# A change to a kernel

A Trainium2 kernel in raw Bass. Each change is traced through the code before it is run; then its result is given, and at the end why.

## The inputs

From the reference program:

~~~python
kernel_name = 'mk_conv_attn_hybrid_d2_conv_nchw256_bb8e4e'
~~~

The reference program's inputs, by name, type and shape:

~~~text
x: float32 [8, 256, 64, 64]
L0_conv_W_reduce: float32 [64, 256]
L0_conv_W_proj: float32 [256, 64]
L1_attn_W_qkv: float32 [256, 384]
L1_attn_W_out: float32 [128, 256]
L1_attn_b_out: float32 [256]
L1_ffn_gate_w: float32 [256, 8]
L1_ffn_gate_b: float32 [8]
L1_ffn_w1: float32 [8, 256, 1024]
L1_ffn_b1: float32 [8, 1024]
L1_ffn_w2: float32 [8, 1024, 256]
L1_ffn_b2: float32 [8, 256]
~~~

## The kernel

This version passes the check below. Parts that the changes do not touch are left out, as marked.

~~~python
import concourse.bass as bass
from concourse import mybir
from concourse.alu_op_type import AluOpType as ALU
from contextlib import ExitStack
import math
F32 = mybir.dt.float32
F32R = mybir.dt.float32r
I32 = mybir.dt.int32
U32 = mybir.dt.uint32
ACT = mybir.ActivationFunctionType
AX = mybir.AxisListType.X
P = 128
C = 256
HALVES = C // P
R = 64
W = 64
WIN = 7
HD = 128
DH = 32
NE = 8
FF = 1024
FB = FF // P
TILES = 32
GRP = 4
GC = GRP * P
GROUPS = TILES // GRP
PAIRS = TILES // 2
HALO = 3 * W
EROW = 640
ROW = 260
# ... lines 31 to 36 stand in the diff
    tokens = nb * TILES * P
    cap = max(1, math.ceil(1.25 * tokens / NE))
    ntile = -(-(tokens + NE * (STILE - 1)) // STILE)
# ... lines 40 to 70 left out
def build(nc, s, x, w_reduce, w_proj, w_qkv, w_out, b_out, gate_w, gate_b, w1, b1, w2, b2, konst, band, out):
    NB, NT, CP, CAP = s["nb"], s["ntile"], s["cp"], s["cap"]
# ... lines 73 to 75 left out
    with ctx:
        def sem(name):
            return ctx.enter_context(nc.semaphore(name))
        rows = nc.dram_tensor("routed_rows", (s["rows"], ROW), F32).ap()
        primer = nc.dram_tensor("primer", (6, 16), F32).ap()
        toks = nc.dram_tensor("token_rows", (s["tokens"], C), F32).ap()
        def sb(name, shape, dt=F32, to=None):
            return (to or ctx).enter_context(nc.sbuf_tensor(name, shape, dt))
        primed = sb("primed", [1, 16])
        KON = sb("KON", [P, K_N])
        WR = sb("WR", [P, HALVES, R])
        WRr = sb("WRr", [R, C])
        WP = sb("WP", [R, C])
        WPr = sb("WPr", [P, HALVES, R])
        WQ = sb("WQ", [P, HALVES, HD])
# ... lines 91 to 97 stand in the diff
        B1R = sb("B1R", [NE * FB, P])
        B1T = sb("B1T", [P, NE * FB])
        ONES = sb("ONES", [P, P])
# ... lines 101 to 111 left out
        def sa(name, shape, dt=F32):
            return sb(name, shape, dt, ctx_a)
        XB = sa("XB", [P, 2, HALVES, GC])
        TT = sa("TT", [P, 2, TILES, ROW])
        FT = sa("FT", [P, TILES + 4, R + 1])
        FN = sa("FN", [P, 2, GRP, R])
# ... lines 118 to 120 left out
        CR = sa("CR", [P, 2, 2 * (R + 1)])
        CT = sa("CT", [R, 2, 2 * P])
# ... lines 123 to 129 left out
        LN = sa("LN", [P, 6, TILES])
        NMR = sa("NMR", [P, TILES])
        XN = sa("XN", [P, 2, GRP, C])
        XT = sa("XT", [P, 2, HALVES, GC])
        KC = sa("KC", [HD, TILES * P])
        KE = sa("KE", [HD, 2, GC])
        KT = sa("KT", [P, 2, GC])
        KMX = sa("KMX", [HD, GROUPS])
        KNM = sa("KNM", [HD, 1])
        KSUM = sa("KSUM", [HD, GROUPS])
        KDEN = sa("KDEN", [HD, 1])
# ... lines 141 to 148 stand in the diff
        OH = sa("OH", [P, TILES, NE])
        MX = sa("MX", [P, TILES])
        SC = sa("SC", [P, NE * (TILES + 1)])
        SO = sa("SO", [P, NE * (TILES + 1)])
# ... lines 153 to 158 stand in the diff
        W2R = sb("W2R", [P, FB, C])
        W1H = sb("W1H", [P, 2, HALVES, FF], F32R)
        W1L = sb("W1L", [P, 2, HALVES, FF], F32R)
        W2H = sb("W2H", [P, 2, FB, C], F32R)
        W2L = sb("W2L", [P, 2, FB, C], F32R)
        B1 = sb("B1", [P, 2, FB])
        B2 = sb("B2", [P, 2, C])
        XR = sb("XR", [P, 2, GRP, ROW])
        HN = sb("HN", [P, GRP, C])
# ... lines 168 to 180 left out
        YG = spread[:, :, 0:GRP * C].rearrange("p q (k c) -> p q k c", c=C)
        OB = spread[:, :, GRP * C:2 * GRP * C].rearrange("p q (a n) -> p q a n", a=HALVES)
        PS = ctx.enter_context(nc.psum_tensor("PS", [P, 8 * GC], F32))
        B = [PS[:, i * GC:(i + 1) * GC] for i in range(8)]
        ident = KON[:, K_ID:K_ID + P]
        tri = KON[:, K_TRI:K_TRI + P]
# ... lines 187 to 194 left out
        CREDIT = 8
        STORES = 16
        carrier = sem("carrier")
        k_in = sem("k_in")
        x_in = [sem(f"x_in{q}") for q in range(2)]
        pe_prep, dve_prep, pool_prep = sem("pe_prep"), sem("dve_prep"), sem("pool_prep")
        pass_done = {e: sem(f"pass_done_{e}") for e in ("pe", "act", "dve")}
        bank_free = sem("bank_free")
        pe_feat, act_xt, dve_feat = sem("pe_feat"), sem("act_xt"), sem("dve_feat")
        act_sq, dve_ssm, act_nrm = sem("act_sq"), sem("dve_ssm"), sem("act_nrm")
        dve_fn, pe_fh, act_fh = sem("dve_fn"), sem("pe_fh"), sem("act_fh")
        pool_ms, pe_gram, act_e, pool_mask = sem("pool_ms"), sem("pe_gram"), sem("act_e"), sem("pool_mask")
        pe_corr, dve_cr, pe_ct, act_ct, pe_proj, dve_t = (sem(n) for n in (
            "pe_corr", "dve_cr", "pe_ct", "act_ct", "pe_proj", "dve_t"))
        dve_var, act_std = sem("dve_var"), sem("act_std")
        xn_done, pe_xt, xt_high, xt_low = sem("xn_done"), sem("pe_xt"), sem("xt_high"), sem("xt_low")
        pe_k, act_kc, dve_knm = sem("pe_k"), sem("act_kc"), sem("dve_knm")
# ... lines 212 to 219 stand in the diff
        r_in = [sem(f"r_in{q}") for q in range(2)]
        y_out = [sem(f"y_out{q}") for q in range(2)]
        t_out, g_in = sem("t_out"), [sem(f"g_in{q}") for q in range(2)]
        act_w1, act_w2, pool_w1, pool_w2 = sem("act_w1"), sem("act_w2"), sem("pool_w1"), sem("pool_w2")
        act_hn, pe_ht, act_ht, dve_ht, pe_h, act_h, dve_hl, pe_y, dve_yp, dve_y = (sem(n) for n in (
            "act_hn", "pe_ht", "act_ht", "dve_ht", "pe_h", "act_h", "dve_hl", "pe_y", "dve_yp", "dve_y"))
        pe_ot, act_ot, dve_ot = sem("pe_ot"), sem("act_ot"), sem("dve_ot")
        o_out = [sem(f"o_out{q}") for q in range(2)]
        pe_credit = (pe_feat, pe_fh, pe_gram, pe_corr, pe_ct, pe_proj, pe_xt, pe_k, pe_kt, pe_g, pe_attn,
                     pe_ht, pe_h, pe_y, pe_ot)
        act_credit = (act_cn, act_xt, act_sq, act_fh, act_e, act_ct, xt_high, act_kc, act_ke, act_w1, act_w2, act_hn, act_ht, act_h, act_ot)
# ... lines 231 to 236 stand in the diff
            for e, done in pass_done.items():
                if e != me:
                    eng.wait_ge(done, n + 1)
            stand_alone(eng)
        def pass_ends(eng, me):
            eng.drain().then_inc(pass_done[me], 1)
        def groups(eng, item):
            with eng.Fori(0, GROUPS // 2 - 1) as h:
                for q in range(2):
                    item(2 * h + q, q, 2)
            for q in range(2):
# ... lines 248 to 255 stand in the diff
        w1_v = w1.rearrange("e (a c) f -> e c a f", a=HALVES)
        w2_v = w2.rearrange("e (k f) c -> e f k c", f=P)
        block = ctx.enter_context(nc.Block())
        NCONST = 14
        @block.sync
        def _(sp):
            qkv = w_qkv.rearrange("(a c) f -> c a f", a=HALVES)
            sp.dma_start(KON[:, :], konst).then_inc(k_in, 16)
            sp.dma_start(WRr[:, :], w_reduce).then_inc(k_in, 16)
            sp.dma_start(B1R[:, :], b1.rearrange("e (k f) -> (e k) f", f=P)).then_inc(k_in, 16)
            sp.dma_start(WPr[:, :, :], w_proj.rearrange("(a c) r -> c a r", a=HALVES)).then_inc(k_in, 16)
# ... lines 267 to 273 stand in the diff
            sp.dma_start(FH[R:P, :].rearrange("p (n w) -> p n w", w=W),
                         band[:, 0:W].unsqueeze(1).to_broadcast([W, FHW // W, W])).then_inc(k_in, 16)
# ... lines 276 to 282 stand in the diff
                    with sp.Fori(0, GROUPS // 2) as h:
                        for q in range(2):
# ... lines 285 to 293 stand in the diff
                sp.dma_start(rows[bass.ds(n, STILE), :].rearrange("(p k) c -> p (k c)", p=P), ZR).then_inc(fill, 16)
            sp.dma_start(rows[s["zero"]:s["zero"] + STILE, :].rearrange("(p k) c -> p (k c)", p=P), ZR).then_inc(fill, 16)
            sp.wait_ge(fill, 16 * (NE + 1))
            def load_weights(t):
                e = sp.value_load(TABI[0:1, 0, bass.ds(t, 1)], min_val=0, max_val=NE - 1)
                for split in (act_w1, act_w2, pool_w1, pool_w2):
                    sp.wait_ge(split, CREDIT + t)
                sp.dma_start(W1R[:, :, :], w1_v[bass.ds(e, 1), :, :, :].rearrange("o c a f -> c (o a) f")).then_inc(raw_in, 16)
                sp.dma_start(W2R[:, :, :], w2_v[bass.ds(e, 1), :, :, :].rearrange("o f k c -> f (o k) c")).then_inc(raw_in, 16)
            def load_rows(t, q):
# ... lines 304 to 306 left out
                sp.dma_start(XR[:, q, :, :], rows[bass.ds(r, STILE), :].rearrange("(p k) c -> p k c", p=P)).then_inc(r_in[q], 16)
                sp.dma_start(B1[:, q, :], B1T[:, bass.ds(e * FB, FB)]).then_inc(r_in[q], 16)
                sp.dma_start(B2[:, q, :], b2[bass.ds(e, 1), :].to_broadcast([P, C])).then_inc(r_in[q], 16)
# ... lines 310 to 318 left out
            for q in range(2):
                sp.wait_ge(y_out[q], STORES + 16 * GRP * NT // 2)
            with sp.Fori(0, NB * GROUPS // 2) as h:
                for q in range(2):
                    sp.wait_ge(pe_ot, CREDIT + 2 * h + q - 1)
                    sp.dma_start(YG[:, q, :, :], toks[bass.ds(h * 2 * GC + q * GC, GC), :]
                                 .rearrange("(k p) c -> p k c", p=P)).then_inc(g_in[q], 16)
        @block.tensor
        def _(pe):
            mm, tr = nc.tensor.matmul, nc.tensor.transpose
            for c in pe_credit:
# ... lines 330 to 347 stand in the diff
                            pe.wait_ge(bank_free, b * (GROUPS // 2) + h + 1)
                        if k % GRP == 0:
                            pe.wait_ge(x_in[q], 16 * (b * (GROUPS // 2) + h + 1))
                        if k % 2 == 0:
                            pe.wait_ge(act_xt, CREDIT + b * PAIRS + h * GRP + k // 2 - 3)
                        for a in range(HALVES):
                            mm(PS[:, bass.ds(h * GC + 4 * GC + k * R, R)], XB[:, q, a, sl], WR[:, a, :], start=a == 0, stop=a == 1)
# ... lines 355 to 360 stand in the diff
                        n = b * GROUPS + 2 * h + q
                        pe.wait_ge(dve_fn, CREDIT + n + 1)
                        pe.wait_ge(act_fh, CREDIT + n - 1)
                        stand_alone(pe)
                        for k in range(GRP):
                            last = tr(B[4 + q][0:R, bass.ts(k, P)], FN[:, q, k, :], ident)
                        last.then_inc(pe_fh, 1)
            def window_pass(b, v):
# ... lines 369 to 375 left out
                def project(n, j):
                    pe.wait_ge(act_ct, CREDIT + n + 1)
                    pe.wait_ge(dve_t, CREDIT + n - 1)
                    for t in range(2):
                        last = mm(B[5 + j % 2][:, bass.ts(t, C)], CT[:, j % 2, bass.ts(t, P)], WP[:, :],
                                  start=True, stop=True)
                    last.then_inc(pe_proj, 1)
                def pairs(h, peeled):
                    for j in range(4):
# ... lines 385 to 390 left out
                        for t in range(2):
                            for d in range(-2, 3):
                                last = mm(B[2 + j % 2][:, t * (R + 1):(t + 1) * (R + 1)],
# ... lines 394 to 396 left out
                        last.then_inc(pe_corr, 1)
# ... lines 398 to 401 left out
                        for t in range(2):
                            last = tr(B[4][0:R, bass.ts(t, P)], CR[:, j % 2, t * (R + 1):t * (R + 1) + R], ident)
                        last.then_inc(pe_ct, 1)
# ... lines 405 to 410 left out
            def normed_to_channels(n, q):
                for k in range(GRP):
                    pe.wait_ge(xn_done, n * GRP + k + 1)
                    if k == 0:
                        pe.wait_ge(xt_high, CREDIT + n - 1)
                        pe.wait_ge(xt_low, CREDIT + n - 1)
                    for a in range(HALVES):
                        last = tr(B[2 * q + a][:, bass.ts(k, P)], XN[:, q, k, bass.ts(a, P)], ident)
                last.then_inc(pe_xt, 1)
            def channels_ready(n):
# ... lines 421 to 427 stand in the diff
                    channels_ready(first + g)
                    pe.wait_ge(act_kc, CREDIT + b * GROUPS + g - 1)
                    for a in range(HALVES):
                        last = mm(B[4 + q][:, :], WK[:, a, :], XT[:, q, a, :], start=a == 0, stop=a == 1)
                    last.then_inc(pe_k, 1)
                normed_to_channels(first, 0)
                groups(pe, keys)
            def context_pass(b, v):
                mm(B[6][:, 0:HALVES * HD], ZEROS[:, 0:P], ZEROS[:, :], start=True, stop=False, skip_group_check=True)
                def weights(g, q):
# ... lines 438 to 440 left out
                    for k in range(GRP):
                        last = tr(B[q][:, bass.ts(k, P)], KE[:, q, bass.ts(k, P)], ident)
                    last.then_inc(pe_kt, 1)
                def sums(g, q, left):
# ... lines 445 to 448 left out
                    for k in range(GRP):
                        for a in range(HALVES):
                            last = mm(B[6][:, bass.ts(a, HD)], XN[:, q, k, bass.ts(a, P)], KT[:, q, bass.ts(k, P)],
                                      start=False, stop=False, skip_group_check=True)
                    last.then_inc(pe_g, 1)
                weights(0, 0)
                groups(pe, sums)
                pe.wait_ge(dve_fold, 3 * b + 1)
                for a in range(HALVES):
# ... lines 458 to 508 stand in the diff
                pe.wait_ge(dve_ht, CREDIT + t)
                for k in range(GRP):
                    for a in range(HALVES):
                        last = tr(B[a][:, bass.ts(k, P)], HN[:, k, bass.ts(a, P)], ident)
                last.then_inc(pe_ht, 1)
            def split_product(out, terms, first, last):
                for n, (a, b) in enumerate(terms):
# ... lines 516 to 518 left out
            with pe.Fori(0, NT // 2) as h:
                for q in range(2):
# ... lines 521 to 525 left out
                    for f in range(FB):
                        pe.wait_ge(act_h, CREDIT + t * FB + f - 3)
                        for a in range(HALVES):
                            wh, wl = W1H[:, q, a, bass.ts(f, P)], W1L[:, q, a, bass.ts(f, P)]
                            last = split_product(B[(2, 3, 4, 7)[f % 4]][:, :],
                                                 ((wh, HTH[:, q, a, :]), (wh, HTL[:, q, a, :]), (wl, HTH[:, q, a, :])),
                                                 a == 0, a == HALVES - 1)
                        last.then_inc(pe_h, 1)
                    for k in range(GRP):
# ... lines 535 to 541 left out
                        for f in range(FB):
                            if k == 0:
                                pe.wait_ge(dve_hl, CREDIT + t * FB + f + 1)
                            hh, hl = HSH[:, f, bass.ts(k, P)], HSL[:, f, bass.ts(k, P)]
                            last = split_product(B[5 + k // 2][:, bass.ts(k % 2, C)],
                                                 ((hh, W2H[:, q, f, :]), (hh, W2L[:, q, f, :]), (hl, W2H[:, q, f, :])),
                                                 f == 0, f == FB - 1)
                        if k % 2 == 1:
                            last.then_inc(pe_y, 1)
            with pe.Fori(0, NB * GROUPS // 2) as h:
                for q in range(2):
# ... lines 553 to 555 left out
                    pe.wait_ge(g_in[q], 16 * (h + 1))
                    for k in range(GRP):
                        for a in range(HALVES):
                            last = tr(B[2 * q + a][:, bass.ts(k, P)], YG[:, q, k, bass.ts(a, P)], ident)
                    last.then_inc(pe_ot, 1)
        @block.scalar
        def _(act):
            A = nc.scalar.activation
# ... lines 564 to 572 stand in the diff
                        i = h * 2 * GRP + 2 * k
                        act.wait_ge(pe_feat, CREDIT + b * TILES + i + 2)
                        A(TT[:, v, bass.ds(i, 2), 0:C], B[k].rearrange("p (o c) -> p o c", c=C),
                          ACT.Copy).then_inc(act_xt, 1)
                with act.Fori(0, GROUPS // 2) as h:
                    act.wait_ge(dve_feat, CREDIT + b * (GROUPS // 2) + h + 1)
                    A(SQ[:, bass.ds(h * 2 * GRP, 2 * GRP), :], FT[:, bass.ds(h * 2 * GRP + 2, 2 * GRP), 0:R],
# ... lines 580 to 582 left out
            def map_pass(b, v):
                with act.Fori(0, GROUPS // 2) as h:
                    for q in range(2):
                        act.wait_ge(pe_fh, CREDIT + b * GROUPS + 2 * h + q + 1)
                        A(FH[0:R, bass.ds(h * 2 * GC + q * GC + HALO, GC)], B[4 + q][0:R, :], ACT.Copy).then_inc(act_fh, 1)
            def window_pass(b, v):
# ... lines 589 to 604 left out
                A(LN[:, 4, :], LN[:, 3, :], ACT.Sqrt).then_inc(act_std, 1)
            def to_xt(n, q, a, copied):
                act.wait_ge(pe_xt, CREDIT + n + 1)
                A(XT[:, q, a, :], B[2 * q + a][:, :], ACT.Copy).then_inc(copied, 1)
            def both_halves(n, q):
                to_xt(n, q, 0, xt_low)
                to_xt(n, q, 1, xt_high)
            def normed(v, g, q, k):
                i = g * GRP + k
# ... lines 614 to 620 stand in the diff
                    act.wait_ge(pe_k, CREDIT + b * GROUPS + g + 1)
                    A(KC[:, bass.ds(g * GC, GC)], B[4 + q][:, :], ACT.Copy).then_inc(act_kc, 1)
                both_halves(first, 0)
                groups(act, keys)
            def context_pass(b, v):
                act.wait_ge(dve_knm, b + 1)
                stand_alone(act)
                with act.Fori(0, GROUPS // 2) as h:
                    for q in range(2):
                        n = b * GROUPS + 2 * h + q
                        act.wait_ge(pe_kt, CREDIT + n - 1)
                        A(KE[:, q, :], KC[:, bass.ds(h * 2 * GC + q * GC, GC)], ACT.Exp, bias=KNM[:, :],
                          accum_out=KSUM[:, bass.ds(2 * h + q, 1)]).then_inc(act_ke, 1)
                        act.wait_ge(pe_g, CREDIT + n - 1)
                        normed(v, 2 * h + q, q, 2)
# ... lines 636 to 642 stand in the diff
                        normed(v, g, q, k).then_inc(xn_done, 1)
                def tiles(g, q, left):
                    if left:
                        to_xt(first + g + 1, 1 - q, 1, xt_high)
                    if left > 1:
                        norm(g + 2, q)
                norm(0, 0)
                norm(1, 1)
                to_xt(first, 0, 1, xt_high)
                groups(act, tiles)
# ... lines 653 to 664 stand in the diff
                                               attention_pass, routing_pass)):
                        if n:
                            pass_starts(act, "act", (2 * bb + v) * NPASS + n)
                        stage(2 * bb + v, v)
                        pass_ends(act, "act")
# ... lines 670 to 672 left out
            def normed_rows(t, q):
                act.wait_ge(r_in[q], 48 * (t // 2 + 1) if isinstance(t, int) else 24 * (t + 2 - q))
                act.wait_ge(pe_ht, CREDIT + t)
                for k in range(GRP):
                    last = A(HN[:, k, :], XR[:, q, k, 0:C], ACT.Identity, bias=XR[:, q, k, SHIFT:SHIFT + 1],
# ... lines 678 to 695 left out
            with act.Fori(0, NT // 2) as h:
                for q in range(2):
                    t = 2 * h + q
                    for f in range(FB):
                        act.wait_ge(pe_h, CREDIT + t * FB + f + 1)
# ... lines 701 to 707 left out
            with act.Fori(0, NB * GROUPS // 2) as h:
                for q in range(2):
                    act.wait_ge(pe_ot, CREDIT + 2 * h + q + 1)
                    act.wait_ge(o_out[q], STORES + 16 * h)
                    A(OB[:, q, 1, :], B[2 * q + 1][:, :], ACT.Copy).then_inc(act_ot, 1)
        @block.vector
        def _(dve):
            V = nc.vector
            for c in dve_credit:
                dve.sem_inc(c, CREDIT)
            dve.sem_inc(pass_done["dve"], 1)
            dve.sem_inc(bank_free, GROUPS // 2)
            V.memset(ONES[:, :], 1.0)
            V.memset(ZEROS[:, :], 0.0)
            V.memset(FT[:, :, :], 0.0)
# ... lines 723 to 738 stand in the diff
                return TT[:, v, bass.ds(i, 1), 0:C].rearrange("p o c -> p (o c)")
            def feature_pass(b, v):
                with dve.Fori(0, GROUPS // 2) as h:
                    i = h * 2 * GRP
                    dve.wait_ge(pe_feat, CREDIT + b * TILES + i + 2 * GRP)
                    V.tensor_copy(FT[:, bass.ds(i + 2, 2 * GRP), 0:R],
                                  PS[:, bass.ds(h * GC + 4 * GC, GC)].rearrange("p (i r) -> p i r", r=R)).then_inc(dve_feat, 1)
# ... lines 746 to 753 left out
            def map_pass(b, v):
                with dve.Fori(0, GROUPS // 2) as h:
                    for q in range(2):
                        dve.wait_ge(pe_fh, CREDIT + b * GROUPS + 2 * h + q - 1)
                        i = h * 2 * GRP + q * GRP
                        V.tensor_tensor(FN[:, q, :, :], FT[:, bass.ds(i + 2, GRP), 0:R],
                                        RN[:, bass.ds(i, GRP)].unsqueeze(2).to_broadcast([P, GRP, R]),
                                        ALU.mult).then_inc(dve_fn, 1)
            def statistics(b, which):
# ... lines 763 to 772 left out
                V.tensor_tensor(LN[:, 3, :], LN[:, 1, :], LN[:, 2, :], ALU.add).then_inc(dve_var, 1)
# ... lines 774 to 809 left out
            def norm(v, g, q, tiles=GRP):
                for k in range(tiles):
                    i = g * GRP + k
                    last = V.tensor_scalar(XN[:, q, k, :], tile_of(v, i), LN[:, 0, bass.ds(i, 1)], LN[:, 5, bass.ds(i, 1)],
                                           ALU.subtract, ALU.mult)
# ... lines 815 to 821 stand in the diff
                        norm(v, g + 2, q)
                    dve.wait_ge(act_kc, CREDIT + b * GROUPS + g + 1)
                    V.reduce_max(KMX[:, bass.ds(g, 1)], KC[:, bass.ds(g * GC, GC)], AX)
                norm(v, 0, 0)
                norm(v, 1, 1)
                groups(dve, tiles)
# ... lines 828 to 831 left out
            def context_pass(b, v):
# ... lines 833 to 841 left out
                V.tensor_copy(GT[:, :, :].rearrange("p a d -> p (a d)"), B[6][:, 0:HALVES * HD]).then_inc(dve_fold, 1)
                dve.wait_ge(act_ke, CREDIT + (b + 1) * GROUPS)
                V.reduce_sum(KDEN[:, :], KSUM[:, :], AX)
                dve.drain()
                V.reciprocal(KRD[:, :], KDEN[:, :])
                dve.wait_ge(pe_fold, 3 * b + 1)
# ... lines 848 to 858 stand in the diff
                def tiles(g, q, left):
                    if left:
# ... lines 861 to 889 stand in the diff
                V.tensor_tensor(LX[:, :, :], LG[:, :, :], top, ALU.subtract).then_inc(dve_lx, 1)
                V.tensor_tensor(OH[:, :, :], LG[:, :, :], top, ALU.is_ge)
                dve.drain()
                V.tensor_tensor(LG[:, :, :], OH[:, :, :], w8.unsqueeze(1).to_broadcast(wide), ALU.mult)
                dve.drain()
                V.reduce_max(MX[:, :], LG[:, :, :], AX)
                dve.drain()
                V.tensor_tensor(OH[:, :, :], LG[:, :, :], top, ALU.is_equal).then_inc(dve_oh, 1)
                dve.wait_ge(act_ex, b + 1)
                V.reduce_sum(PRBS[:, :], EX[:, :, :], AX)
                dve.drain()
                V.reciprocal(TT[:, v, :, PRB], PRBS[:, :])
                V.tensor_copy(TT[:, v, :, SHIFT], NMR[:, :])
                V.tensor_copy(TT[:, v, :, RSTD], LN[:, 5, :])
# ... lines 904 to 910 stand in the diff
                dve.drain()
                V.tensor_copy(CARRY[:, :], so[:, :, TILES])
                V.tensor_tensor(LX[:, :, :], B[7][:, 0:TILES * NE].rearrange("p (i e) -> p i e", e=NE),
                                so[:, :, 0:TILES].rearrange("p e i -> p i e"), ALU.add)
                dve.drain().then_inc(bank_free, 1)
                V.tensor_tensor(LX[:, :, :], LX[:, :, :], OH[:, :, :], ALU.mult)
                V.tensor_tensor(LG[:, :, :], OH[:, :, :], ebase.unsqueeze(1).to_broadcast(wide), ALU.mult)
# ... lines 918 to 934 left out
                dve.drain().then_inc(dve_slot, 1)
# ... lines 936 to 970 left out
            V.tensor_tensor(TAB[:, 1, :], TAB[:, 1, :], TT8[:, :, 0], ALU.mult)
            dve.drain()
            V.tensor_tensor(TAB[:, 1, :], TAB[:, 1, :], TAB[:, 2, :], ALU.add)
            dve.drain()
            V.tensor_copy(TABI[:, :, :].rearrange("p a t -> p (a t)"), TAB[:, :, :].rearrange("p a t -> p (a t)"))
            for q in range(2):
# ... lines 977 to 983 stand in the diff
            dve.drain().then_inc(tab_done, 1)
            def low_rows(t, q):
                dve.wait_ge(act_ht, CREDIT + t + 1)
                for a in range(HALVES):
                    V.tensor_tensor(HTL[:, q, a, :], B[a][:, :], HTH[:, q, a, :].bitcast(F32), ALU.subtract)
                dve.drain().then_inc(dve_ht, 1)
            def outputs(t, q, g, h):
                pair = [P, 2, C]
                dve.wait_ge(pe_y, CREDIT + 2 * t + g + 1)
                V.tensor_tensor(YU[:, g, :, :], B[5 + g][:, :].rearrange("p (k c) -> p k c", c=C),
                                B2[:, q, :].unsqueeze(1).to_broadcast(pair), ALU.add).then_inc(dve_yp, 1)
# ... lines 995 to 1006 left out
                if g == 0:
                    dve.wait_ge(y_out[q], STORES + 16 * GRP * h)
# ... lines 1009 to 1013 left out
            with dve.Fori(0, NT // 2) as h:
                for q in range(2):
                    t = 2 * h + q
                    for f in range(FB):
                        dve.wait_ge(act_h, CREDIT + t * FB + f + 1)
                        V.tensor_tensor(HSL[:, f, :], HSF[:, f, :], HSH[:, f, :].bitcast(F32),
                                        ALU.subtract).then_inc(dve_hl, 1)
# ... lines 1021 to 1023 left out
            with dve.Fori(0, NB * GROUPS // 2) as h:
                for q in range(2):
                    dve.wait_ge(pe_ot, CREDIT + 2 * h + q + 1)
                    dve.wait_ge(o_out[q], STORES + 16 * h)
                    V.tensor_copy(OB[:, q, 0, :], B[2 * q][:, :]).then_inc(dve_ot, 1)
        @block.gpsimd
        def _(pool):
            G = nc.gpsimd
            for c in pool_credit:
                pool.sem_inc(c, CREDIT)
            pool.memset(primed[:, :], 0.0)
            pool.drain()
            pool.sem_inc(pool_prep, 1)
            for n, c in enumerate((*scat, *y_out, *o_out)):
                pool.dma_start(primer[n:n + 1, :], primed[0:1, :]).then_inc(c, STORES)
            prepared(pool)
            def window_pass(b, v):
                nm = TILES + 4
                def centre(m, k):
# ... lines 1043 to 1045 left out
                    G.tensor_copy(MS[0:R, k % 4, :], FH[0:R, bass.ds(m * P + HALO, P)]).then_inc(pool_ms, 1)
# ... lines 1047 to 1061 left out
                        for t in range(2):
                            cut(m + t, 2 * j + 4 + t)
            def attention_pass(b, v):
# ... lines 1065 to 1071 stand in the diff
                pool.wait_ge(dve_slot, b + 1)
                for g in range(GROUPS):
                    q = g % 2
                    pool.wait_ge(scat[q], STORES + 16 * GRP * (b * (GROUPS // 2) + g // 2))
                    stand_alone(pool)
                    for k in range(GRP):
                        i = g * GRP + k
                        G.indirect_dma_start(rows, bass.IndirectOffsetOnAxis(ap=SLI[:, i:i + 1].bitcast(U32), axis=0),
                                             TT[:, v, i, :], None, bounds_check=s["rows"] - 1, oob_is_err=False).then_inc(scat[q], 16)
                for q in range(2):
                    pool.wait_ge(scat[q], STORES + 16 * GRP * (b + 1) * (GROUPS // 2))
# ... lines 1083 to 1091 left out
            def low_w1(t, q):
                pool.wait_ge(act_w1, CREDIT + t + 1)
                stand_alone(pool)
                G.tensor_tensor(W1L[:, q, :, :].rearrange("p a f -> p (a f)"), W1R[:, :, :].rearrange("p a f -> p (a f)"),
                                W1H[:, q, :, :].bitcast(F32).rearrange("p a f -> p (a f)"),
                                ALU.subtract).then_inc(pool_w1, 1)
            def low_w2(t, q):
                pool.wait_ge(act_w2, CREDIT + t + 1)
                stand_alone(pool)
                G.tensor_tensor(W2L[:, q, :, :].rearrange("p a f -> p (a f)"), W2R[:, :, :].rearrange("p a f -> p (a f)"),
                                W2H[:, q, :, :].bitcast(F32).rearrange("p a f -> p (a f)"),
                                ALU.subtract).then_inc(pool_w2, 1)
# ... lines 1104 to 1125 left out
            for q in range(2):
                pool.wait_ge(o_out[q], STORES + 16 * NB * GROUPS // 2)
# ... lines 1128 to 1146 left out
~~~

## The check

Each version is built for the chip and then run in the instruction-level simulator with its race detector on. The run must end, and the outputs must be finite and agree with the reference within bounds. A version can fail by a data race, a semaphore race, a deadlock, NaN or inf, wrong values, a read of memory that it has not written, or a refusal by the build. The simulator fills memory that was never written with NaN and refuses most reads of bytes that still belong to an earlier tile.

## Change 1, to the kernel above

~~~diff
--- before.py
+++ after.py
@@ -31,6 +31,7 @@
 NOWHERE = float(2 ** 22)
 PEN = -30000.0
 FMAX = 3.4028234663852886e38
+CX = C + 2 * NE
 STILE = 512
 SHIFT, RSTD, PRB, TOK = 256, 257, 258, 259
 def sizes(nb):
@@ -91,7 +92,9 @@
         WK = sb("WK", [P, HALVES, HD])
         WV = sb("WV", [P, HALVES, HD])
         WQT = sb("WQT", [HD, C])
-        WO = sb("WO", [HD, C])
+        WO = sb("WO", [HD, C + NE])
+        BG = sb("BG", [P, NE])
+        CG = sb("CG", [P, NE])
         BO = sb("BO", [P, C])
         GW = sb("GW", [P, HALVES, NE])
         GB = sb("GB", [P, NE])
@@ -141,8 +144,10 @@
         KRD = sa("KRD", [HD, 1])
         GT = sa("GT", [P, HALVES, HD])
         CTM = sa("CTM", [HD, HD])
-        M1 = sa("M1", [HD, C])
-        AW = sa("AW", [P, HALVES, C])
+        M1 = sa("M1", [HD, C + NE])
+        AW = sa("AW", [P, HALVES, CX])
+        LN1 = sa("LN1", [P, 2, TILES])
+        GP = sa("GP", [P, TILES, 2 * NE])
         LG = sa("LG", [P, TILES, NE])
         LX = sa("LX", [P, TILES, NE])
         EX = sa("EX", [P, TILES, NE])
@@ -153,6 +158,7 @@
         POS = sa("POS", [P, 4, TILES])
         PRBS = sa("PRBS", [P, TILES])
         SLI = sa("SLI", [P, TILES], I32)
+        WOT, BOT = ([XT[:, q, a, :] for a in range(HALVES)] for q in range(2))
         SQ = KC[:, 0:TILES * R].rearrange("p (i r) -> p i r", r=R)
         ctx_a.close()
         W1R = sb("W1R", [P, HALVES, FF])
@@ -212,8 +218,8 @@
         act_cn, act_ke, pe_kt, dve_kt, pe_g = sem("act_cn"), sem("act_ke"), sem("pe_kt"), sem("dve_kt"), sem("pe_g")
         pe_fold, dve_fold = sem("pe_fold"), sem("dve_fold")
         pool_bias, pe_attn, dve_t2 = sem("pool_bias"), sem("pe_attn"), sem("dve_t2")
-        pe_logit, dve_lx, act_ex, dve_oh, pe_count, dve_slot = (sem(n) for n in (
-            "pe_logit", "dve_lx", "act_ex", "dve_oh", "pe_count", "dve_slot"))
+        dve_lx, act_ex, dve_oh, pe_count, dve_slot = (sem(n) for n in (
+            "dve_lx", "act_ex", "dve_oh", "pe_count", "dve_slot"))
         scat = [sem(f"scat{q}") for q in range(2)]
         tab_done, fill = sem("tab_done"), sem("fill")
         raw_in = sem("raw_in")
@@ -231,6 +237,11 @@
         dve_credit = (dve_feat, dve_fn, dve_cr, dve_t, xt_low, dve_kt, dve_t2, dve_ht,
                       dve_hl, dve_yp, dve_y, dve_ot)
         pool_credit = (pool_ms, pool_mask, pool_bias, pool_w1, pool_w2)
+        QUARTERS = 4
+        def store_tokens(eng, b, v, h):
+            part = TILES // QUARTERS
+            eng.dma_start(toks[bass.ds(b * TILES * P + h * part * P, part * P), :].rearrange("(i p) c -> p i c", p=P),
+                          TT[:, v, bass.ds(h * part, part), 0:C]).then_inc(t_out, 16)
         def stand_alone(eng):
             eng.sem_inc(carrier, 1)
         def pass_starts(eng, me, n):
@@ -248,8 +259,8 @@
                 item(GROUPS - 2 + q, q, 1 - q)
         def prepared(eng):
             eng.wait_ge(k_in, 16 * NCONST)
-            eng.wait_ge(pe_prep, 1)
-            eng.wait_ge(dve_prep, 2)
+            eng.wait_ge(pe_prep, 2)
+            eng.wait_ge(dve_prep, 3)
             eng.wait_ge(pool_prep, 1)
         x_v = x.rearrange("b (a c) h w -> b c a (h w)", a=HALVES)
         out_v = out.rearrange("b (a c) h w -> b c a (h w)", a=HALVES)
@@ -267,7 +278,7 @@
             sp.dma_start(WQ[:, :, :], qkv[:, :, 0:HD]).then_inc(k_in, 16)
             sp.dma_start(WK[:, :, :], qkv[:, :, HD:2 * HD]).then_inc(k_in, 16)
             sp.dma_start(WV[:, :, :], qkv[:, :, 2 * HD:3 * HD]).then_inc(k_in, 16)
-            sp.dma_start(WO[:, :], w_out).then_inc(k_in, 16)
+            sp.dma_start(WO[:, 0:C], w_out).then_inc(k_in, 16)
             sp.dma_start(BO[:, :], b_out.unsqueeze(0).to_broadcast([P, C])).then_inc(k_in, 16)
             sp.dma_start(GW[:, :, :], gate_w.rearrange("(a c) e -> c a e", a=HALVES)).then_inc(k_in, 16)
             sp.dma_start(GB[:, :], gate_b.unsqueeze(0).to_broadcast([P, NE])).then_inc(k_in, 16)
@@ -276,7 +287,6 @@
             for v in range(2):
                 sp.dma_start(MS[R:P, :, v * W:(v + 1) * W],
                              band[:, W:].unsqueeze(1).to_broadcast([W, 4, W])).then_inc(k_in, 16)
-            sp.sem_inc(t_out, 32)
             with sp.Fori(0, NB // 2) as bb:
                 for v in range(2):
                     b = 2 * bb + v
@@ -285,9 +295,9 @@
                             sp.wait_ge(pe_feat, b * TILES + h * 2 * GRP + (q + 1) * GRP)
                             sp.dma_start(XB[:, q, :, :], x_v[bass.ds(b, 1), :, :, bass.ds(h * 2 * GC + q * GC, GC)]
                                          .rearrange("o c a n -> c (o a) n")).then_inc(x_in[q], 16)
-                    sp.wait_ge(dve_t2, CREDIT + (b + 1) * TILES)
-                    sp.dma_start(toks[bass.ds(b * TILES * P, TILES * P), :].rearrange("(i p) c -> p i c", p=P),
-                                 TT[:, v, :, 0:C]).then_inc(t_out, 16)
+                    with sp.Fori(0, QUARTERS - 1) as h:
+                        sp.wait_ge(dve_t2, CREDIT + b * TILES + (h + 1) * (TILES // QUARTERS))
+                        store_tokens(sp, b, v, h)
             sp.wait_ge(tab_done, 1)
             for e in range(NE):
                 n = sp.value_load(NROWI[0:1, e:e + 1], min_val=0, max_val=s["zero"])
@@ -330,18 +340,28 @@
                 pe.sem_inc(c, CREDIT)
             pe.sem_inc(pass_done["pe"], 1)
             pe.wait_ge(k_in, 16 * NCONST)
+            tr(B[3][:, 0:NE * FB], B1R[:, :], ident[0:NE * FB, 0:NE * FB])
             for a in range(HALVES):
                 tr(B[0][:, a * R:(a + 1) * R], WRr[:, a * P:(a + 1) * P], ident[0:R, 0:R])
                 tr(B[1][0:R, a * P:(a + 1) * P], WPr[:, a, :], ident)
                 tr(B[2][:, a * P:(a + 1) * P], WQ[:, a, :], ident)
-            tr(B[3][:, 0:NE * FB], B1R[:, :], ident[0:NE * FB, 0:NE * FB])
+                tr(B[4][:, a * P:(a + 1) * P], WO[:, a * P:(a + 1) * P], ident)
+                tr(B[5][:, a * P:(a + 1) * P], BO[:, a * P:(a + 1) * P], ident)
+            pe.drain().then_inc(pe_prep, 1)
+            pe.wait_ge(dve_prep, 2)
+            for n, lhs in enumerate((WOT, BOT, (ONES, ONES))):
+                for a in range(HALVES):
+                    mm(B[6][:, n * NE:(n + 1) * NE], lhs[a][:, 0:P], GW[:, a, :], start=a == 0, stop=a == 1)
             pe.drain().then_inc(pe_prep, 1)
             prepared(pe)
+            def counts(b):
+                pe.wait_ge(dve_oh, b + 1)
+                stand_alone(pe)
+                oh = OH[:, :, :].rearrange("p i e -> p (i e)")
+                mm(B[7][:, 0:TILES * NE], tri, oh, start=True, stop=True)
+                mm(B[7][:, TILES * NE:2 * TILES * NE], ONES[:, :], oh, start=True, stop=True).then_inc(pe_count, 1)
             def feature_pass(b, v):
-                pe.wait_ge(xt_high, CREDIT + b * 3 * GROUPS)
-                pe.wait_ge(xt_low, CREDIT + b * 3 * GROUPS)
-                stand_alone(pe)
-                with pe.Fori(0, GROUPS // 2) as h:
+                def tiles(h):
                     for k in range(2 * GRP):
                         q, sl = k // GRP, bass.ts(k % GRP, P)
                         if k == 0:
@@ -355,6 +375,10 @@
                         for a in range(HALVES):
                             last = tr(B[k // 2][:, bass.ds((k % 2) * C + a * P, P)], XB[:, q, a, sl], ident)
                         last.then_inc(pe_feat, 1)
+                tiles(0)
+                counts(b)
+                with pe.Fori(0, GROUPS // 2 - 1) as h:
+                    tiles(h + 1)
             def map_pass(b, v):
                 with pe.Fori(0, GROUPS // 2) as h:
                     for q in range(2):
@@ -421,7 +445,7 @@
                 pe.wait_ge(xt_high, CREDIT + n + 1)
                 pe.wait_ge(xt_low, CREDIT + n + 1)
             def key_pass(b, v):
-                first = b * 3 * GROUPS
+                first = b * 2 * GROUPS
                 def keys(g, q, left):
                     if left:
                         normed_to_channels(first + g + 1, 1 - q)
@@ -458,51 +482,35 @@
                     last = mm(B[0][:, 0:HD], WV[:, a, :], GT[:, a, :], start=a == 0, stop=a == 1)
                 last.then_inc(pe_fold, 1)
                 pe.wait_ge(dve_fold, 3 * b + 2)
-                mm(B[1][:, 0:C], CTM[:, :], WO[:, :], start=True, stop=True).then_inc(pe_fold, 1)
+                mm(B[1][:, 0:C + NE], CTM[:, :], WO[:, :], start=True, stop=True).then_inc(pe_fold, 1)
                 pe.wait_ge(dve_fold, 3 * b + 3)
                 for a in range(HALVES):
-                    last = mm(B[2][:, bass.ts(a, C)], WQT[:, bass.ts(a, P)], M1[:, :], start=True, stop=True)
+                    last = mm(B[2 + a][:, 0:C + NE], WQT[:, bass.ts(a, P)], M1[:, :], start=True, stop=True)
                 last.then_inc(pe_fold, 1)
             def attention_pass(b, v):
-                first = b * 3 * GROUPS + GROUPS
+                first = b * 2 * GROUPS + GROUPS
                 def attention(g, q, left):
                     if left:
                         normed_to_channels(first + g + 1, 1 - q)
                     channels_ready(first + g)
                     for k in range(GRP):
-                        if k % 2 == 0:
-                            pe.wait_ge(dve_t2, CREDIT + b * TILES + g * GRP + k - 6)
+                        pe.wait_ge(dve_t2, CREDIT + b * TILES + g * GRP + k - 3)
                         for a in range(HALVES):
-                            last = mm(B[4 + 2 * q + k // 2][:, bass.ts(k % 2, C)], XT[:, q, a, bass.ts(k, P)],
+                            last = mm(B[4 + k][:, 0:CX], XT[:, q, a, bass.ts(k, P)],
                                       AW[:, a, :], start=a == 0, stop=a == 1)
                         last.then_inc(pe_attn, 1)
                 normed_to_channels(first, 0)
                 groups(pe, attention)
-            def routing_pass(b, v):
-                first = b * 3 * GROUPS + 2 * GROUPS
-                def logits(g, q, left):
-                    if left:
-                        normed_to_channels(first + g + 1, 1 - q)
-                    channels_ready(first + g)
-                    for k in range(GRP):
-                        for a in range(HALVES):
-                            last = mm(B[6][:, bass.ds(g * GRP * NE + k * NE, NE)], XT[:, q, a, bass.ts(k, P)],
-                                      GW[:, a, :], start=a == 0, stop=a == 1)
-                    last.then_inc(pe_logit, 1)
-                normed_to_channels(first, 0)
-                groups(pe, logits)
-                pe.wait_ge(dve_oh, b + 1)
-                oh = OH[:, :, :].rearrange("p i e -> p (i e)")
-                mm(B[7][:, 0:TILES * NE], tri, oh, start=True, stop=True)
-                mm(B[7][:, TILES * NE:2 * TILES * NE], ONES[:, :], oh, start=True, stop=True).then_inc(pe_count, 1)
             with pe.Fori(0, NB // 2) as bb:
                 for v in range(2):
                     for n, stage in enumerate((feature_pass, map_pass, window_pass, key_pass, context_pass,
-                                               attention_pass, routing_pass)):
+                                               attention_pass)):
                         if n:
                             pass_starts(pe, "pe", (2 * bb + v) * NPASS + n)
                         stage(2 * bb + v, v)
                         pass_ends(pe, "pe")
+                    pass_ends(pe, "pe")
+            counts(NB)
             def rows_to_channels(t, q):
                 pe.wait_ge(act_hn, CREDIT + t + 1)
                 pe.wait_ge(act_ht, CREDIT + t)
@@ -564,9 +572,10 @@
             for c in act_credit:
                 act.sem_inc(c, CREDIT)
             act.sem_inc(pass_done["act"], 1)
+            act.sem_inc(t_out, 128)
             prepared(act)
             def feature_pass(b, v):
-                act.wait_ge(t_out, 16 * b + 16)
+                act.wait_ge(t_out, 64 * b + 64)
                 stand_alone(act)
                 with act.Fori(0, GROUPS // 2) as h:
                     for k in range(GRP):
@@ -614,7 +623,7 @@
                 return A(XN[:, q, k, :], TT[:, v, bass.ds(i, 1), 0:C].rearrange("p o c -> p (o c)"), ACT.Identity,
                          bias=NMR[:, bass.ds(i, 1)], scale=LN[:, 5, bass.ds(i, 1)])
             def key_pass(b, v):
-                first = b * 3 * GROUPS
+                first = b * 2 * GROUPS
                 def keys(g, q, left):
                     if left:
                         both_halves(first + g + 1, 1 - q)
@@ -636,7 +645,7 @@
                         normed(v, 2 * h + q, q, 3)
                         act.drain().then_inc(act_cn, 1)
             def attention_pass(b, v):
-                first = b * 3 * GROUPS + GROUPS
+                first = b * 2 * GROUPS + GROUPS
                 def norm(g, q):
                     act.wait_ge(pe_xt, CREDIT + first + g - 1)
                     for k in range(GRP):
@@ -653,12 +662,10 @@
                 act.wait_ge(dve_var, 2 * b + 2)
                 A(LN[:, 4, :], LN[:, 3, :], ACT.Sqrt).then_inc(act_std, 1)
             def routing_pass(b, v):
-                with act.Fori(0, GROUPS // 2) as h:
-                    for q in range(2):
-                        both_halves(b * 3 * GROUPS + 2 * GROUPS + 2 * h + q, q)
                 act.wait_ge(dve_lx, b + 1)
                 A(EX[:, :, :].rearrange("p i e -> p (i e)"), LX[:, :, :].rearrange("p i e -> p (i e)"),
                   ACT.Exp).then_inc(act_ex, 1)
+                store_tokens(act, b, v, QUARTERS - 1)
             with act.Fori(0, NB // 2) as bb:
                 for v in range(2):
                     for n, stage in enumerate((feature_pass, map_pass, window_pass, key_pass, context_pass,
@@ -723,16 +730,27 @@
             V.memset(FH[0:R, :], 0.0)
             V.memset(ER[:, :, :], 0.0)
             V.memset(CARRY[:, :], 0.0)
+            V.memset(OH[:, :, :], 0.0)
             V.memset(TT[:, :, :, C:ROW], 0.0)
             dve.drain()
             V.memset(FT[:, 2:TILES + 2, R:R + 1], 1.0)
             dve.drain().then_inc(dve_prep, 1)
+            dve.sem_inc(dve_oh, 1)
             dve.wait_ge(k_in, 16 * NCONST)
             dve.wait_ge(pe_prep, 1)
             V.tensor_copy(WR[:, :, :].rearrange("p a r -> p (a r)"), B[0][:, 0:HALVES * R])
             V.tensor_copy(WP[:, :], B[1][0:R, 0:C])
             V.tensor_copy(WQT[:, :], B[2][:, 0:C])
             V.tensor_copy(B1T[:, :], B[3][:, 0:NE * FB])
+            for a in range(HALVES):
+                V.tensor_copy(WOT[a][:, 0:P], B[4][:, a * P:(a + 1) * P])
+                V.tensor_copy(BOT[a][:, 0:P], B[5][:, a * P:(a + 1) * P])
+                V.tensor_copy(AW[:, a, C + NE:CX], GW[:, a, :])
+            dve.drain().then_inc(dve_prep, 1)
+            dve.wait_ge(pe_prep, 2)
+            V.tensor_copy(WO[:, C:C + NE], B[6][:, 0:NE])
+            V.tensor_copy(BG[:, :], B[6][:, NE:2 * NE])
+            V.tensor_copy(CG[:, :], B[6][:, 2 * NE:3 * NE])
             dve.drain().then_inc(dve_prep, 1)
             prepared(dve)
             def tile_of(v, i):
@@ -815,7 +833,7 @@
                     if tiles == GRP:
                         last.then_inc(xn_done, 1)
             def key_pass(b, v):
-                first = b * 3 * GROUPS
+                first = b * 2 * GROUPS
                 def tiles(g, q, left):
                     if left > 1:
                         dve.wait_ge(pe_xt, CREDIT + first + g + 1)
@@ -848,11 +866,12 @@
                 V.tensor_tensor(CTM[:, :], B[0][:, 0:HD], blockmask, ALU.mult).then_inc(dve_fold, 1)
                 dve.drain()
                 dve.wait_ge(pe_fold, 3 * b + 2)
-                V.tensor_scalar_mul(M1[:, :], B[1][:, 0:C], KRD[:, :]).then_inc(dve_fold, 1)
+                V.tensor_scalar_mul(M1[:, :], B[1][:, 0:C + NE], KRD[:, :]).then_inc(dve_fold, 1)
                 dve.wait_ge(pe_fold, 3 * b + 3)
-                V.tensor_copy(AW[:, :, :].rearrange("p a c -> p (a c)"), B[2][:, :])
+                for a in range(HALVES):
+                    V.tensor_copy(AW[:, a, 0:C + NE], B[2 + a][:, 0:C + NE])
             def attention_pass(b, v):
-                first = b * 3 * GROUPS + GROUPS
+                first = b * 2 * GROUPS + GROUPS
                 def to_xt(n, q):
                     dve.wait_ge(pe_xt, CREDIT + n + 1)
                     V.tensor_copy(XT[:, q, 0, :], B[2 * q][:, :]).then_inc(xt_low, 1)
@@ -861,29 +880,40 @@
                         to_xt(first + g + 1, 1 - q)
                     for k in range(GRP):
                         i = g * GRP + k
-                        if k % 2 == 0:
-                            dve.wait_ge(pe_attn, CREDIT + b * TILES + i + 2)
+                        dve.wait_ge(pe_attn, CREDIT + b * TILES + i + 1)
+                        V.tensor_copy(GP[:, bass.ds(i, 1), :].rearrange("p o e -> p (o e)"), B[4 + k][:, C:CX])
                         dve.wait_ge(pool_bias, CREDIT + b * TILES + i + 1)
-                        V.tensor_tensor(tile_of(v, i), B[4 + 2 * q + k // 2][:, bass.ts(k % 2, C)], tile_of(v, i),
-                                        ALU.add).then_inc(dve_t2, 1)
+                        V.tensor_tensor(tile_of(v, i), B[4 + k][:, 0:C], tile_of(v, i), ALU.add).then_inc(dve_t2, 1)
                         if k % 2 == 1:
                             dve.drain()
                             for j in (i - 1, i):
                                 V.bn_stats(ST[:, bass.ds(j, 1), :].rearrange("p o c -> p (o c)"), tile_of(v, j))
+                V.tensor_copy(LN1[:, 0, :], LN[:, 0, :])
+                V.tensor_copy(LN1[:, 1, :], LN[:, 4, :])
                 to_xt(first, 0)
                 groups(dve, tiles)
                 statistics(b, 1)
             def routing_pass(b, v):
-                dve.sem_inc(bank_free, 2)
-                with dve.Fori(0, GROUPS // 2) as h:
-                    for q in range(2):
-                        dve.wait_ge(pe_xt, CREDIT + b * 3 * GROUPS + 2 * GROUPS + 2 * h + q - 1)
-                        norm(v, 2 * h + q, q)
-                dve.wait_ge(pe_logit, (b + 1) * GROUPS)
+                dve.sem_inc(bank_free, 3)
                 wide = [P, TILES, NE]
-                V.tensor_tensor(LG[:, :, :], B[6][:, 0:TILES * NE].rearrange("p (i e) -> p i e", e=NE),
-                                GB[:, :].unsqueeze(1).to_broadcast(wide), ALU.add)
-                dve.drain().then_inc(bank_free, 1)
+                def by_token(a):
+                    return a.unsqueeze(2).to_broadcast(wide)
+                def by_expert(a):
+                    return a.unsqueeze(1).to_broadcast(wide)
+                V.tensor_tensor(LG[:, :, :], GP[:, :, NE:2 * NE], by_token(LN1[:, 1, :]), ALU.mult)
+                V.tensor_tensor(LN1[:, 0, :], LN1[:, 0, :], LN[:, 0, :], ALU.subtract)
+                dve.drain()
+                V.tensor_tensor(LG[:, :, :], LG[:, :, :], GP[:, :, 0:NE], ALU.add)
+                V.tensor_tensor(LX[:, :, :], by_token(LN1[:, 0, :]), by_expert(CG[:, :]), ALU.mult)
+                dve.drain()
+                V.tensor_tensor(LG[:, :, :], LG[:, :, :], by_expert(BG[:, :]), ALU.add)
+                dve.drain()
+                V.tensor_tensor(LG[:, :, :], LG[:, :, :], LX[:, :, :], ALU.add)
+                dve.drain()
+                V.tensor_tensor(LG[:, :, :], LG[:, :, :], by_token(LN[:, 5, :]), ALU.mult)
+                dve.drain()
+                V.tensor_tensor(LG[:, :, :], LG[:, :, :], by_expert(GB[:, :]), ALU.add)
+                dve.drain()
                 V.reduce_max(MX[:, :], LG[:, :, :], AX)
                 dve.drain()
                 top = MX[:, :].unsqueeze(2).to_broadcast(wide)
@@ -904,7 +934,7 @@
                 sc = SC[:, :].rearrange("p (e j) -> p e j", e=NE)
                 so = SO[:, :].rearrange("p (e j) -> p e j", e=NE)
                 V.tensor_copy(sc[:, :, 0], CARRY[:, :])
-                dve.wait_ge(pe_count, b + 1)
+                dve.wait_ge(pe_count, b + 2)
                 V.tensor_copy(sc[:, :, 1:TILES + 1], B[7][:, TILES * NE:2 * TILES * NE].rearrange("p (i e) -> p e i", e=NE))
                 dve.drain()
                 V.tensor_tensor_scan(SO[:, :], scanmask, SC[:, :], 0.0, ALU.mult, ALU.add)
@@ -977,7 +1007,7 @@
                 dve.wait_ge(scat[q], STORES + 16 * GRP * NB * GROUPS // 2)
             for e in ("pe", "act"):
                 dve.wait_ge(pass_done[e], NB * NPASS + 1)
-            dve.wait_ge(t_out, 32 + 16 * NB)
+            dve.wait_ge(t_out, 128 + 64 * NB)
             V.memset(ZR, 0.0)
             dve.drain()
             V.memset(ZR.rearrange("p (k c) -> p k c", c=ROW)[:, :, TOK], NOWHERE)
@@ -1065,7 +1095,7 @@
                 with pool.Fori(0, GROUPS // 2) as h:
                     for k in range(2 * GRP):
                         i = h * 2 * GRP + k
-                        pool.wait_ge(xn_done, (b * 3 + 1) * TILES + i + 1)
+                        pool.wait_ge(xn_done, (b * 2 + 1) * TILES + i + 1)
                         tile = TT[:, v, bass.ds(i, 1), 0:C].rearrange("p o c -> p (o c)")
                         G.tensor_tensor(tile, tile, BO[:, :], ALU.add).then_inc(pool_bias, 1)
             def scatter(b, v):
~~~

### Trace

1. The hunks, in diff order.
- `CX = C + 2 * NE` = 272. `WO` grows to 264 columns; `BG`, `CG`, `LN1`, `GP` are new; `M1` is 264 wide and `AW` 272.
- `WOT`, `BOT` are views of `XT`. `pe_logit` goes.
- `store_tokens`: quarter stores of `TT` to `toks`, +16 on `t_out`.
- `prepared` waits for `pe_prep` 2 and `dve_prep` 3.
- Sync: `sem_inc(t_out, 32)` goes; three quarter stores per batch.
- PE prep: transposes into B[4], B[5], matmuls into B[6]. `counts(b)` moves to after the first trip of the feature pass (B[7]); the `xt_high`/`xt_low` waits go.
- Strides become `2 * GROUPS`; the fold uses B[2] and B[3]; attention uses B[4+k]; PE routing goes, and an extra `pass_ends` and `counts(NB)` are added.
- ACT: `sem_inc(t_out, 128)`, wait `64 * b + 64`, fourth quarter stored from ACT.
- DVE: prep copies, `OH` memset, `GP` copies, routing arithmetic, `bank_free` +3, `pe_count` b+2, final `t_out` wait. Pool: `xn_done` stride 2.

2. Preparation. `tr(B[4]..., WO[:, a*P...])` needs `WO[:, 0:C]`, which a `k_in` load fills before PE passes `16 * NCONST`; the number of `k_in` loads is unchanged. DVE copies to `WOT[a][:, 0:P]` and drains to `dve_prep` 2; PE waits for 2, then multiplies with `GW`. `ONES` was set before `dve_prep` 1. The B[6] groups run one after another in columns 0–23, so a later start clears only bits of finished groups. DVE waits `pe_prep` 2 before filling `WO[:, C:C+NE]`, `BG`, `CG`. Every byte has a writer before its reader. `XT` is reused in the key pass only after `dve_prep` 3. Closed.

3. Algebra. The normalised tile is (t − m1)/s1, so t = xn·s1 + m1. The new row is attn + t + BO, and its logits are (attn·GW + s1·xn·GW + (m1 − m2)·sum GW + BO·GW)·r2 + GB. `GP[..., 0:NE]` comes from `M1`'s extra columns and `GP[..., NE:]` from `GW` in `AW[:, a, C+NE:CX]`. `LN1` holds `LN[:, 0]` and `LN[:, 4]`, the Sqrt output, copied before `statistics(b, 1)` runs. The DVE lines match term by term, with drains between dependent operations. Only rounding differs.

4. Attention banks. Tile i writes B[4+k], 272 fp32 columns, within 512. Its wait `dve_t2 >= CREDIT + 32b + i - 3` means tile i−4 has been read. For i = 0 that is the previous batch's surplus; for i = 4 it needs one tile of this batch; for i = 31 it needs 28. DVE's `GP` copy precedes the incrementing add on the same engine; the Trainium skill calls the VectorE queue strict FIFO. Closed.

5. Can the removed `xt_high`/`xt_low` waits let feature(b+1) overwrite B[0]–B[3] early? The last `channels_ready(first + 7)`, n = 16b + 15, waits both copies to CREDIT + 16b + 16 before the last attention matmuls. The copies out are done; closed.

6. `counts`. `dve_oh` starts at 1, so counts(0) multiplies the zeroed `OH` and gives `pe_count` 1. counts(1) waits for 2, issued by routing 0; DVE routing 0 waits `pe_count` 2. A cycle? tiles(0) of batch b+1 needs `act_xt` at most CREDIT + 16(b+1), all from batch b, and `bank_free` 4(b+1)+1, met by the +3 at routing start (4 + 4b + 3). `dve_oh` is raised before DVE waits for `act_ex`. tiles(3) needs 4b + 8, given only by the drain after B[7] is read. No cycle and no bank conflict. The last `counts(NB)` serves the last routing.

7. Pass counts. PE has six stages plus an extra `pass_ends`, seven increments, matching the former seven stages. DVE's end wait `NB * NPASS + 1` is reached; the last `counts` finishes before through `pe_count` NB + 1. Closed.

8. Sync order. Loads of batch b+1 follow three stores that wait for 24 tiles of attention b; that attention needs no load of b+1. No cycle. The fourth store on ACT follows `dve_lx`, later than the last `dve_t2` write of that quarter. Its source is therefore written.

9. `t_out`. ACT adds 128; each batch adds 3·16 from sync's queue and 16 from ACT's queue. `act.wait_ge(t_out, 64 * b + 64)`: b = 0 needs 64 and b = 1 needs 128, both from the credit. b = 2 needs 192, meant to be credit plus batch 0's four stores, because `A(TT[:, v, ...])` rewrites slot v = 0.
Which increments can meet 192? Before feature(2), sync has been allowed to issue batch 1's quarters 0–2 (they wait only on `dve_t2`) and ACT has issued batch 1's quarter 3. Several stores of 16 can be in flight, and one of batch 1's can stand in for ACT's batch 0 quarter 3. For instance, sync's three of batch 0 and sync's first of batch 1 give 192 while ACT's batch 0 quarter 3 is still reading TT tiles 24–31.

10. Does something else order ACT's batch 0 store before sync's batch 1 stores? Sync waits only `pe_feat` and `dve_t2`, and neither depends on `t_out`. ACT at b = 1 is content with the 128 credit. No printed line closes it. The Trainium skill's DMA page says two DMAs in flight on one semaphore can fill each other's count, and that nothing orders DMAs across engines.
The earlier kernel also had batch 1's store outstanding at that wait, but both stores came from one issuer, sync, in issue order. The change adds a second issuer, so even an in-order view of each queue no longer fixes which increment meets 192. This needs NB of at least 4; NB's value is not printed, and with NB = 2 only the credit waits and the complete final wait `128 + 64 * NB` occur.

11. Remaining places. Pool's `xn_done` base (2b+1)·32 matches 64 increments per batch. `B[2 + a][:, 0:264]` fits a bank. Space growth is about 2.5 KiB per partition; the total cannot be formed.

12. Weighing. The arithmetic, banks, pass counts and `counts` handshake all close. The open place is `t_out`: two DMA queues increment it with nothing between them, and an intermediate wait at b = 2 guards a rewrite of `TT`. Timing would usually favour the older store, so values would likely be right; the unordered increments are what the check should flag. The forecast is a semaphore race, with doubt left for a small NB or a lenient detector.

Verdict before the run: it fails with a semaphore race (chance of passing: 36 in 100).

### Result

The version failed with a semaphore race.

~~~text
SemaphoreRace: Activation (I-4014) waits for semaphore $163 t_out >= 192, which can be met by Activation (I-4784) (incremented it to 192) and also by Activation (I-5593) (incremented it to 256): on hardware the wait may pass after either.
~~~

## Trying a fix

Steps 9 and 10 found it: Activation's wait for 192 guards slot 0, yet 192 is met by batch 0's store I-4784 while batch 1's I-5593, reaching 256, increments unordered `t_out`. Repair: one semaphore per `TT` slot, so only batches sharing `v` are counted.

~~~diff
--- before.py
+++ after.py
@@ -226,5 +226,5 @@
         r_in = [sem(f"r_in{q}") for q in range(2)]
         y_out = [sem(f"y_out{q}") for q in range(2)]
-        t_out, g_in = sem("t_out"), [sem(f"g_in{q}") for q in range(2)]
+        t_out, g_in = [sem(f"t_out{q}") for q in range(2)], [sem(f"g_in{q}") for q in range(2)]
         act_w1, act_w2, pool_w1, pool_w2 = sem("act_w1"), sem("act_w2"), sem("pool_w1"), sem("pool_w2")
         act_hn, pe_ht, act_ht, dve_ht, pe_h, act_h, dve_hl, pe_y, dve_yp, dve_y = (sem(n) for n in (
@@ -242,5 +242,5 @@
             part = TILES // QUARTERS
             eng.dma_start(toks[bass.ds(b * TILES * P + h * part * P, part * P), :].rearrange("(i p) c -> p i c", p=P),
-                          TT[:, v, bass.ds(h * part, part), 0:C]).then_inc(t_out, 16)
+                          TT[:, v, bass.ds(h * part, part), 0:C]).then_inc(t_out[v], 16)
         def stand_alone(eng):
             eng.sem_inc(carrier, 1)
@@ -573,8 +573,9 @@
                 act.sem_inc(c, CREDIT)
             act.sem_inc(pass_done["act"], 1)
-            act.sem_inc(t_out, 128)
+            for v in range(2):
+                act.sem_inc(t_out[v], 64)
             prepared(act)
             def feature_pass(b, v):
-                act.wait_ge(t_out, 64 * b + 64)
+                act.wait_ge(t_out[v], 32 * b + 64 - 32 * v)
                 stand_alone(act)
                 with act.Fori(0, GROUPS // 2) as h:
@@ -1008,5 +1009,6 @@
             for e in ("pe", "act"):
                 dve.wait_ge(pass_done[e], NB * NPASS + 1)
-            dve.wait_ge(t_out, 128 + 64 * NB)
+            for v in range(2):
+                dve.wait_ge(t_out[v], 64 + 32 * NB)
             V.memset(ZR, 0.0)
             dve.drain()
~~~

With b = 2·bb + v the wait becomes 64·bb + 64: the credit plus every earlier store of that slot. The next stores on that semaphore follow the wait through the tile writes, so none can stand in. Each final count is 64 + 64·NB/2. The semaphore total stays as before the change, because `pe_logit` went. A left-out use of `t_out` or a fault hidden behind this message is the remaining risk. Chance of passing: 85 in 100.

The patched version passed the check.

The run confirms that the split clears the race in the simulator; the patched version was not run on a chip. It cures the fault: slot 0's wait at b = 2 needs 128, which is the credit of 64 and all four of batch 0's stores, and slot 1's stores no longer count towards it. It gives up no overlap and keeps the quarter stores on both issuers. The forecast's left-out use of `t_out` did not show.

## Why change 1 failed

What decides the case is that, with equal DMA increments such as these stores', an increment which a wait did not count is safe only when it is ordered after the wait, or after the increments that the wait counted. Batch 1's stores had neither order. The Trainium skill's DMA page gives the hardware side: DMAs in flight on one semaphore can fill each other's count. On a chip, `TT` could be overwritten under a store; not run.

Before the change one store per batch went out from one queue, and the next batch's store could be outstanding there too.

The trace in hindsight. The forecast was right, and steps 9 and 10 decided it. One clause of step 10 is too broad: `pe_feat` and `dve_t2` do depend on `t_out`, because ACT's feature pass waits on it before it raises `act_xt`. At b = 1 the credit meets that wait, as the step's next sentence says, so its conclusion stands. Step 9's example used sync's first batch 1 store; the message names two ACT increments, the same fault by another combination. I-5593 follows I-4784 in ACT's issue order, but nothing orders its increment after I-4784's, which the wait counted. The doubt whether NB reaches 4 is settled, since a wait for 192 occurred. Step 10's account of what protected the earlier kernel remains a guess about the checker. The passing run of the patched version shows that no second fault that the check reports stood behind this one, and that the space total left open in step 11 did not stop the run.

To carry over. For each wait for at least a count, look for an increment that it did not count and that is ordered neither after the wait nor after the increments it counted. Splitting a store over two issuing engines onto one semaphore is one way to get such an increment; a semaphore per buffer slot, with the next reuse ordered after the wait, removes it.
